# A change to a kernel

A Trainium2 kernel in raw Bass. Each change is traced through the code before it is run; then its result is given, and at the end why.

## The inputs

The reference program's inputs, by name, type and shape:

~~~text
L0_attn_a_x: float32 [4, 1024, 128]
L0_attn_a_w_wave: float32 [128, 24]
L0_attn_a_b_wave: float32 [24]
L0_attn_a_w_query: float32 [128, 128]
L0_attn_a_b_query: float32 [128]
L0_attn_a_key_weight: float32 [16]
L0_attn_a_w_se1: float32 [128, 32]
L0_attn_a_b_se1: float32 [32]
L0_attn_a_w_se2: float32 [32, 128]
L0_attn_a_b_se2: float32 [128]
L0_attn_a_w_out: float32 [128, 128]
L0_attn_b_W_in: float32 [128, 512]
L0_attn_b_W_A: float32 [256, 16]
L0_attn_b_W_B: float32 [256, 16]
L0_attn_b_W_C: float32 [256, 16]
L0_attn_b_W_out: float32 [256, 128]
L0_attn_b_norm_w: float32 [256]
L0_ffn_ln1_g: float32 [128]
L0_ffn_ln1_b: float32 [128]
L0_ffn_w_qkv: float32 [128, 384]
L0_ffn_b_qkv: float32 [384]
L0_ffn_w_o: float32 [128, 128]
L0_ffn_b_o: float32 [128]
L0_ffn_ln2_g: float32 [128]
L0_ffn_ln2_b: float32 [128]
L0_ffn_gate_w: float32 [128, 8]
L0_ffn_gate_b: float32 [8]
L0_ffn_W1: float32 [8, 128, 512]
L0_ffn_b1: float32 [8, 512]
L0_ffn_W2: float32 [8, 512, 128]
L0_ffn_b2: float32 [8, 128]
L1_attn_a_norm_w: float32 [128]
L1_attn_a_skip_w: float32 [256, 128]
L1_attn_a_in_w: float32 [256, 128]
L1_attn_a_conv_w: float32 [256, 4]
L1_attn_a_conv_b: float32 [256]
L1_attn_a_wd1: float32 [64, 256]
L1_attn_a_wd2: float32 [256, 64]
L1_attn_a_wd2_b: float32 [256]
L1_attn_a_wb: float32 [16, 256]
L1_attn_a_wc: float32 [16, 256]
L1_attn_a_A_log: float32 [256, 16]
L1_attn_a_W_D: float32 [256]
L1_attn_a_out_w: float32 [128, 256]
L1_attn_b_norm_w: float32 [128]
L1_attn_b_norm_b: float32 [128]
L1_attn_b_in_w: float32 [512, 128]
L1_attn_b_in_b: float32 [512]
L1_attn_b_conv_w: float32 [256, 1, 4]
L1_attn_b_conv_b: float32 [256]
L1_attn_b_xproj_w: float32 [33, 256]
L1_attn_b_A_log: float32 [16]
L1_attn_b_D: float32 [256]
L1_attn_b_out_w: float32 [128, 256]
L1_attn_b_out_b: float32 [128]
L1_ffn_gate_w: float32 [128, 8]
L1_ffn_gate_b: float32 [8]
L1_ffn_sw1: float32 [1, 128, 256]
L1_ffn_sb1: float32 [1, 256]
L1_ffn_sw2: float32 [1, 128, 128]
L1_ffn_sb2: float32 [1, 128]
L1_ffn_rw1: float32 [8, 128, 256]
L1_ffn_rb1: float32 [8, 256]
L1_ffn_rw2: float32 [8, 128, 128]
L1_ffn_rb2: float32 [8, 128]
L2_attn_a_attention_mask: int32 [4, 256]
L2_attn_a_ln_attn_g: float32 [128]
L2_attn_a_ln_attn_b: float32 [128]
L2_attn_a_Wq: float32 [128, 128]
L2_attn_a_bq: float32 [128]
L2_attn_a_Wk: float32 [128, 128]
L2_attn_a_bk: float32 [128]
L2_attn_a_Wv: float32 [128, 128]
L2_attn_a_bv: float32 [128]
L2_attn_a_ln_conv_g: float32 [128]
L2_attn_a_ln_conv_b: float32 [128]
L2_attn_a_conv_w: float32 [128, 32, 4]
L2_attn_a_conv_b: float32 [128]
L2_attn_a_ln_boom_g: float32 [128]
L2_attn_a_ln_boom_b: float32 [128]
L2_attn_a_Wb: float32 [512, 128]
L2_attn_a_bb: float32 [512]
L2_attn_a_Wu: float32 [128, 512]
L2_attn_a_bu: float32 [128]
L2_attn_b_W_qkv: float32 [384, 128]
L2_attn_b_b_qkv: float32 [384]
L2_attn_b_W_out: float32 [128, 128]
L2_attn_b_b_out: float32 [128]
L2_ffn_router_weight: float32 [16, 128]
L2_ffn_e_bias: float32 [16]
L2_ffn_gate_w: float32 [16, 64, 128]
L2_ffn_up_w: float32 [16, 64, 128]
L2_ffn_down_w: float32 [16, 128, 64]
L2_ffn_sh_gate_w: float32 [128, 128]
L2_ffn_sh_up_w: float32 [128, 128]
L2_ffn_sh_down_w: float32 [128, 128]
L3_attn_a_g_ln: float32 [128]
L3_attn_a_Wq: float32 [128, 128]
L3_attn_a_Wkv: float32 [128, 256]
L3_attn_a_Wo: float32 [128, 128]
L3_attn_b_Wq: float32 [128, 128]
L3_attn_b_Wk: float32 [128, 128]
L3_attn_b_Wv: float32 [128, 128]
L3_attn_b_Wo: float32 [128, 128]
L3_attn_b_Wg: float32 [16, 128]
L3_attn_b_bg: float32 [16]
L3_ffn_Wr: float32 [128, 32]
L3_ffn_br: float32 [32]
L3_ffn_Wg_s: float32 [128, 64]
L3_ffn_bg_s: float32 [64]
L3_ffn_Wu_s: float32 [128, 64]
L3_ffn_bu_s: float32 [64]
L3_ffn_Wd_s: float32 [64, 128]
L3_ffn_bd_s: float32 [128]
L3_ffn_Wg: float32 [32, 128, 64]
L3_ffn_bg: float32 [32, 64]
L3_ffn_Wu: float32 [32, 128, 64]
L3_ffn_bu: float32 [32, 64]
L3_ffn_Wd: float32 [32, 64, 128]
L3_ffn_bd: float32 [32, 128]
~~~

## The kernel

This version passes the check below. Parts that the changes do not touch are left out, as marked.

~~~python
from collections import namedtuple
from contextlib import ExitStack
import concourse.bass as bass
from concourse import mybir
F32 = mybir.dt.float32
BF16 = mybir.dt.bfloat16
I32 = mybir.dt.int32
U32 = mybir.dt.uint32
ALU = mybir.AluOpType
ACT = mybir.ActivationFunctionType
AX = mybir.AxisListType
BATCH, SEQ, C = 4, 1024, 128
TOKENS = BATCH * SEQ
TB = 512
# ... lines 15 to 22 left out
def norm(nc, name, src, dst, eps, center=True, gain=None, shift=None):
    nt = len(src)
    with ExitStack() as ctx:
# ... lines 26 to 66 left out
        def _(act):
# ... lines 68 to 71 left out
            with act.Fori(0, NTB // 2) as i:
# ... lines 73 to 80 left out
                for j in range(2):
                    act.wait_ge(s.var, i * 2 + j + 1)
                    act.wait_ge(s.rstd_ready, i * 2 + j + 1)
                    nc.scalar.activation(std[:, j, :], var_ps[:, j, :], ACT.Sqrt,
                                         bias=eps_col[:]).then_inc(s.std_ready, 1)
                if n_par:
                    for j in range(2):
# ... lines 88 to 90 left out
                        for t in range(nt):
                            nc.scalar.activation(dst[t][:, tok], dst[t][:, tok], ACT.Identity,
                                                 scale=par[:, 0, t:t + 1] if gain is not None else 1.0,
                                                 bias=par[:, 1, t:t + 1] if shift is not None else 0.0)
# ... lines 95 to 122 left out
def moe(nc, name, kind, h, x, w):
    cfg = MOE[kind]
    E, F, shared, glu = cfg["E"], cfg["F"], cfg["shared"], cfg["glu"]
    n_routed = E * F // 128
    tiles = ([-1] if shared else []) + list(range(n_routed))
    NT = len(tiles)
# ... lines 129 to 131 left out
    with ExitStack() as ctx:
# ... lines 133 to 217 left out
        def _(pe):
            pe.wait_ge(s.consts, CONSTS)
            pe.wait_ge(s.loads, 16 * len(loads))
            with pe.Fori(0, NTB) as b:
# ... lines 222 to 227 left out
                def project(n):
                    t = tiles[n]
                    rows = shared if t < 0 else 128
                    pe.wait_ge(s.gated_ready, b * NT + n + 1)
                    nc.tensor.matmul(gate_ps[0:rows, n % 2, :], sa[:] if t < 0 else wa[:, t, :], hb[:],
                                     start=True, stop=True).then_inc(s.gate, 1)
                    if glu:
                        pe.wait_ge(s.hid1_ready, b * NT + n + 1)
                        nc.tensor.matmul(up_ps[0:rows, n % 2, :], sbb[:] if t < 0 else wb[:, t, :], hb[:],
                                         start=True, stop=True).then_inc(s.up, 1)
# ... lines 238 to 243 left out
                def down(n):
# ... lines 245 to 247 left out
                    last = n == NT - 1
# ... lines 249 to 270 left out
        def _(act):
# ... lines 272 to 275 left out
            with act.Fori(0, NTB) as b:
                act.wait_ge(s.out_read, b + 1)
                nc.scalar.activation(hb[:], h[:, bass.ds(b * TB, TB)], ACT.Copy).then_inc(s.copied, 1)
                def gate(n):
# ... lines 280 to 283 left out
                    bias = 0.0
                    if t < 0 and shared_bias:
                        bias = bsa[0:rows, :]
                    elif t >= 0 and has_bias:
                        bias = ba[:, t:t + 1]
                    nc.scalar.activation(gated[0:rows, n % 2, :], gate_ps[0:rows, n % 2, :],
                                         ACT.Silu if glu else ACT.Relu, bias=bias).then_inc(s.gated_ready, 1)
                if kind in ("L0", "L1"):
                    act.wait_ge(s.route, b + 1)
                    nc.scalar.activation(rt[:], lg[:], ACT.Exp).then_inc(s.expd, 1)
# ... lines 294 to 299 left out
                nc.scalar.activation(wT[:], route_ps[0:E, :], ACT.Copy).then_inc(s.wt, 1)
# ... lines 301 to 303 left out
        def _(dve):
# ... lines 305 to 309 left out
            with dve.Fori(0, NTB) as b:
                CH = {"L0": 10, "L1": 9, "L2": 24, "L3": 7}[kind]
                links = [0]
                def link(ins):
                    links[0] += 1
                    ins.then_inc(s.chain, 1)
                    dve.wait_ge(s.chain, b * CH + links[0])
# ... lines 317 to 337 left out
                if kind in ("L0", "L1"):
                    link(add)
                    link(V.tensor_reduce(small[:, 0, :], lg[:], AX.X, ALU.max))
                    tt(lg[:], lg[:], wide(small[:, 0, :]), ALU.subtract).then_inc(s.route, 1)
# ... lines 342 to 354 left out
                elif kind == "L3":
# ... lines 356 to 358 left out
                    for q in range(SUB):
                        last = V.max(top8[:, q, :], rt[:, q, :])
                    link(last)
                    dve.nop(nofuse=True)
                    for q in range(SUB):
                        last = V.match_replace(rw[:, q, :], top8[:, q, :], rt[:, q, :], -1.0)
# ... lines 365 to 396 left out
                for n, t in enumerate(tiles):
# ... lines 398 to 401 left out
                    bias = 0.0
                    if t < 0 and shared_bias:
                        bias = bsb[0:rows, :]
                    elif t >= 0 and has_bias and glu:
                        bias = bb[:, t:t + 1]
                    if t < 0:
                        V.scalar_tensor_tensor(out=hid[0:rows, n % 2, :], in0=up_ps[0:rows, n % 2, :], scalar=bias,
# ... lines 409 to 413 left out
                    if glu:
                        V.scalar_tensor_tensor(out=hid1[:, n % 2, :], in0=up_ps[:, n % 2, :], scalar=bias,
# ... lines 416 to 418 left out
                    routed = n - (1 if shared else 0)
# ... lines 420 to 430 left out
                if shared and w.get("bias_sd") is not None:
# ... lines 432 to 436 left out
HEADS, DH = 16, 8
PARTS = 3
STACK = PARTS * PARTS * DH
MAXROW = 96
NEG = -1.0e30
def attention_inputs(nc, name, h, scratch, v_all, w):
    inter, bias = w["interleaved"], w.get("bq") is not None
    with ExitStack() as ctx:
# ... lines 445 to 447 left out
        v_ps = ctx.enter_context(nc.psum_tensor(f"{name}_v_ps", [128, TB], F32))
# ... lines 449 to 456 left out
        part = [sb(f"part{n}", [128, 2, TB], BF16) for n in range(PARTS)]
# ... lines 458 to 460 left out
        if bias:
            loads += [(bqk[:, 0:1], column(w["bq"])), (bqk[:, 1:2], column(w["bk"]))]
            if inter:
# ... lines 464 to 466 left out
        OUT = 16 * 2 * PARTS
        block = ctx.enter_context(nc.Block())
        @block.sync
        def _(sp):
            sp.sem_inc(s.written, 1)
            with nc.allow_non_contiguous_dma("biases, one value per partition"):
                for to, source in loads:
                    sp.dma_start(to, source).then_inc(s.loads, 16)
            with sp.Fori(0, BATCH) as b:
                for j in range(2):
                    for n, ready in enumerate((s.part1, s.part2, s.part3)):
                        sp.wait_ge(ready, b * 2 + j + 2)
                        for z in range(2):
                            if inter:
                                to = scratch[z, n, bass.ds(b * HEADS + j * 8, 8)].rearrange(
                                    "e d (u t) -> (d u) e t", u=16)
                                source = part[n][:, z, :].rearrange("p (e t) -> p e t", e=8)
                            else:
                                to = scratch[z, n, bass.ds(b * HEADS, HEADS)].rearrange(
                                    "e d p -> (e d) p")[:, j * TB:(j + 1) * TB]
                                source = part[n][:, z, :]
                            sp.dma_start(to, source).then_inc(s.written, 16)
            sp.wait_ge(s.written, OUT * NTB + 1)
        @block.gpsimd
        def _(pool):
# ... lines 492 to 494 left out
            with pool.Fori(0, BATCH) as b:
                for j in range(2):
# ... lines 497 to 499 left out
                    nc.gpsimd.tensor_tensor(rest[:], full[:], part[0][:], ALU.subtract).then_inc(s.rest_ready, 1)
# ... lines 501 to 503 left out
                    nc.gpsimd.tensor_tensor(rest2[:], rest[:], part[1][:], ALU.subtract).then_inc(s.rest2_ready, 1)
        @block.tensor
        def _(pe):
            pe.wait_ge(s.loads, 16 * len(loads))
            with pe.Fori(0, BATCH) as b:
                for j in range(2):
# ... lines 510 to 516 left out
                    if inter:
# ... lines 518 to 528 left out
        def _(act):
# ... lines 530 to 532 left out
            with act.Fori(0, BATCH) as b:
                for j in range(2):
                    k = b * 2 + j
                    act.wait_ge(s.v_read, k + 1)
                    nc.scalar.activation(hb[:], h[:, bass.ds(b * SEQ + j * TB, TB)], ACT.Copy).then_inc(s.copied, 1)
# ... lines 538 to 540 left out
                    for z in range(2):
                        a = nc.scalar.activation(full[:, z, :], qk_ps[:, z, :], ACT.Identity,
                                                 bias=bqk[:, z:z + 1] if bias else 0.0)
# ... lines 544 to 546 left out
                    nc.scalar.activation(part[0][:], full[:], ACT.Copy).then_inc(s.part1, 1)
        @block.vector
        def _(dve):
# ... lines 550 to 553 left out
            with dve.Fori(0, BATCH) as b:
                for j in range(2):
                    k = b * 2 + j
                    dve.wait_ge(s.v, k + 1)
                    if inter:
                        to = v_all[:, bass.ds(b * HEADS + j * 8, 8), :, 0:DH]
                        source = v_ps[:].rearrange("p (e k d) -> p e k d", e=8, k=8)
                        more = bv[:, 0:64].rearrange("p (k d) -> p k d", k=8).unsqueeze(1).to_broadcast([128, 8, 8, DH])
                        v = nc.vector.tensor_tensor(to, source, more, ALU.add)
                    else:
                        for q in range(4):
                            to = v_all[:, bass.ds(b * HEADS, HEADS), j * 4 + q, 0:DH]
                            source = v_ps[:, q * 128:(q + 1) * 128].rearrange("p (h d) -> p h d", d=DH)
                            if bias:
                                v = nc.vector.tensor_tensor(to, source, bv[:].rearrange("p (h d) -> p h d", d=DH),
                                                            ALU.add)
                            else:
                                v = nc.vector.tensor_copy(to, source)
# ... lines 572 to 578 left out
def attention(nc, name, scratch, v_all, target, w):
    causal, inter = w["causal"], w["interleaved"]
    GROUPS = BATCH * HEADS // 4
    SCALE = float(DH) ** -0.5
    with ExitStack() as ctx:
# ... lines 584 to 587 left out
        s_ps = ps("s_ps", [128, 2, 2, TB])
        max_ps = ps("max_ps", [128, 2, TB])
        o_ps = ps("o_ps", [128, TB])
        y_ps = ps("y_ps", [128, TB])
        qs = sb("qs", [128, 2, 4, SEQ], BF16)
        ks = sb("ks", [128, 2, 4, SEQ], BF16)
        vg = sb("vg", [128, 2, 4, 8, DH + 1])
        prob = sb("prob", [128, 2, 2, TB])
        halves = sb("halves", [128, 2, 16, 2])
        nmax = sb("nmax", [128, 16])
        nrest = sb("nrest", [128, 16])
        nrest2 = sb("nrest2", [128, 16])
        nparts = sb("nparts", [128, 16, PARTS], BF16)
        wo = sb("wo", [128, 4, 128])
        bo = sb("bo", [128, 1])
        total = sb("total", [128, 128])
        ident_bf = sb("ident_bf", [128, 128], BF16)
        zero_bf = sb("zero_bf", [128, TB], BF16)
        o_sb = sb("o_sb", [128, TB])
        inv = sb("inv", [128, TB])
        on = sb("on", [128, TB])
        mask_k = sb("mask_k", [128, 896], BF16) if causal else None
        mask_q = sb("mask_q", [128, 896], BF16) if causal else None
        s = semaphores(nc, name, "loads consts ones stacks0 stacks1 stack_used mx mx_read chain rows_ps rows vg_ready "
                                 "sc prob_ready pv o_copied sums inv_ready on_ready y y_read zeroed")
        stacks = (s.stacks0, s.stacks1)
        bias = w.get("bo") is not None
        LOADS = 16 * (16 + bias)
        STACKS = 16 * 4 * 6
        def units(half):
            return [(j, p) for j in range(4) for p in range(4) if not (causal and half == 0 and p >= 2)]
# ... lines 619 to 624 stand in the diff
        @block.sync
        def _(sp):
            with nc.allow_non_contiguous_dma("rows of heads of 8"):
                for g in range(4):
                    for j in range(4):
                        r = (4 * g + j) * DH
                        if g == 0 and j == 0:
                            sp.wait_ge(s.zeroed, 3)
                        sp.dma_start(wo[32 * j:32 * j + DH, g, :], w["wo"][r:r + DH, :]).then_inc(s.loads, 16)
                if bias:
                    sp.dma_start(bo[:], column(w["bo"])).then_inc(s.loads, 16)
            sp.sem_inc(s.stack_used, 2)
            with sp.Fori(0, GROUPS // 2) as i:
                for z in range(2):
                    sp.wait_ge(s.stack_used, i * 2 + z + 1)
                    for j in range(4):
                        head = bass.ds(i * 8 + z * 4 + j, 1)
                        for n in range(PARTS):
                            r = n * PARTS * DH
                            sp.dma_start(qs[r:r + 24, z, j, :],
                                         scratch[0, n:n + 1, head].rearrange("n e d p -> (n e) d p").to_broadcast(
                                             [PARTS, DH, SEQ])).then_inc(stacks[z], 16)
                            sp.dma_start(ks[r:r + 24, z, j, :],
                                         scratch[1, :, head].rearrange("n e d p -> (n e) d p")).then_inc(stacks[z], 16)
        @block.gpsimd
        def _(pool):
            pool.memset(wo[:], 0.0).then_inc(s.zeroed, 1)
            pool.memset(qs[:], 0.0).then_inc(s.zeroed, 1)
# ... lines 653 to 657 left out
            if causal:
                pool.memset(mask_k[:], 0.0).then_inc(s.consts, 1)
                pool.memset(mask_q[:], 0.0).then_inc(s.consts, 1)
                n = 5
            pool.wait_ge(s.consts, n)
            pool.affine_select(out=total[:].rearrange("p (j d) -> p j d", j=4), in_=total[:].rearrange(
                "p (j d) -> p j d", j=4), compare_op=ALU.not_equal, fill=1.0, base=-DH,
                pattern=[[-32, 4], [0, 32]], channel_multiplier=1).then_inc(s.consts, 1)
            pool.affine_select(out=ident_bf[:], in_=ident_bf[:], compare_op=ALU.not_equal, fill=1.0, base=0,
                               pattern=[[-1, 128]], channel_multiplier=1).then_inc(s.consts, 1)
            if causal:
                pool.affine_select(out=mask_k[:], in_=mask_k[:], compare_op=ALU.is_ge, fill=NEG, base=-384,
                                   pattern=[[1, 896]], channel_multiplier=-1).then_inc(s.consts, 1)
                pool.affine_select(out=mask_q[:], in_=mask_q[:], compare_op=ALU.is_ge, fill=NEG, base=384,
                                   pattern=[[-1, 896]], channel_multiplier=1).then_inc(s.consts, 1)
            pool.sem_inc(s.vg_ready, 2)
            with pool.Fori(0, GROUPS // 2) as i:
                for z in range(2):
                    pool.wait_ge(s.stack_used, i * 2 + z + 1)
                    nc.gpsimd.tensor_copy(vg[:, z], v_all[:, bass.ds(i * 8 + z * 4, 4)]).then_inc(s.vg_ready, 1)
        CONSTS = 9 if causal else 5
        @block.tensor
        def _(pe):
            pe.wait_ge(s.consts, CONSTS)
            pe.wait_ge(s.ones, 1)
# ... lines 683 to 692 stand in the diff
                    off = (q % 4) * 128
                    nc.tensor.matmul(out, ident_bf[:], mask_q[:, 384 - off:896 - off], start=True, stop=False)
# ... lines 695 to 715 stand in the diff
                    if diagonal:
                        off = (kt % 4) * 128
                        nc.tensor.matmul(s_ps[:, n % 2, e, :], ident_bf[:], mask_k[:, 384 - off:896 - off],
                                         start=True, stop=False)
                    mm = nc.tensor.matmul(s_ps[:, n % 2, e, :], ks[0:MAXROW + PARTS, z, j, kt * 128:(kt + 1) * 128],
# ... lines 721 to 843 stand in the diff
    add = outs[0].get("add", False)
    slots = 4 if n_out % 2 == 0 else 2
    with ExitStack() as ctx:
        def sb(n, shape):
            return ctx.enter_context(nc.sbuf_tensor(f"{name}_{n}", shape, F32))
        out_ps = ctx.enter_context(nc.psum_tensor(f"{name}_ps", [128, slots, TB], F32))
        weights = sb("weights", [128, n_out, nk, 128])
        bias = sb("bias", [128, n_out])
        s = semaphores(nc, name, "loads product taken")
        loads = []
        for n, o in enumerate(outs):
            o["rows"] = o["w"][0].shape[-1]
            for k in range(nk):
                kr = o["w"][k].shape[0]
                loads.append((weights[0:kr, n, k, 0:o["rows"]], o["w"][k]))
            if o.get("bias") is not None:
                loads.append((bias[0:o["rows"], n:n + 1], column(o["bias"])))
        block = ctx.enter_context(nc.Block())
        @block.sync
        def _(sp):
            with nc.allow_non_contiguous_dma("biases, one value per partition"):
                for to, source in loads:
                    sp.dma_start(to, source).then_inc(s.loads, 16)
        @block.tensor
        def _(pe):
            pe.wait_ge(s.loads, 16 * len(loads))
            with pe.Fori(0, BATCH) as b:
                for j in range(2):
                    tok = bass.ds(b * SEQ + j * TB, TB)
                    for n, o in enumerate(outs):
# ... lines 874 to 878 left out
                            mm = nc.tensor.matmul(out_ps[0:o["rows"], m % slots, :],
                                                  weights[0:kr, n, k, 0:o["rows"]], src[k][0:kr, tok],
                                                  start=(k == 0), stop=(k == nk - 1))
                        mm.then_inc(s.product, 1)
        def take(engine, compute):
            engine.sem_inc(s.taken, slots)
            engine.wait_ge(s.loads, 16 * len(loads))
            with engine.Fori(0, BATCH) as b:
                for j in range(2):
                    tok = bass.ds(b * SEQ + j * TB, TB)
                    for n, o in enumerate(outs):
# ... lines 890 to 894 left out
        if add:
            @block.vector
            def _(dve):
                def compute(n, o, dst, ps):
                    if o.get("bias") is None:
                        return nc.vector.tensor_tensor(dst, dst, ps, ALU.add)
                    return nc.vector.scalar_tensor_tensor(out=dst, in0=ps, scalar=bias[0:o["rows"], n:n + 1],
                                                          in1=dst, op0=ALU.add, op1=ALU.add)
                take(dve, compute)
        else:
            @block.scalar
            def _(act):
                def compute(n, o, dst, ps):
                    return nc.scalar.activation(
                        dst, ps, o.get("func", ACT.Identity),
                        bias=bias[0:o["rows"], n:n + 1] if o.get("bias") is not None else 0.0)
                take(act, compute)
    release(nc, s)
def causal_conv(nc, name, tiles, weight, shift):
    nt, taps = len(tiles), 4
    with ExitStack() as ctx:
# ... lines 916 to 920 left out
        s = semaphores(nc, name, "loads first chain summed done")
# ... lines 922 to 928 left out
        def _(act):
            act.wait_ge(s.loads, 32)
            with act.Fori(0, BATCH) as b:
                tok = bass.ds(b * SEQ, SEQ)
                for t in range(nt):
                    nc.scalar.activation(acc[:, t % 2], tiles[t][:, tok], ACT.Identity, bias=bt[:, t:t + 1],
                                         scale=wt[:, t, taps - 1:taps]).then_inc(s.first, 1)
                for t in range(nt):
                    act.wait_ge(s.summed, b * nt + t + 1)
                    act.nop(nofuse=True)
                    nc.scalar.activation(tiles[t][:, tok], acc[:, t % 2], ACT.Silu).then_inc(s.done, 1)
                    act.wait_ge(s.done, b * nt + t + 1)
        @block.vector
        def _(dve):
            dve.wait_ge(s.loads, 32)
            with dve.Fori(0, BATCH) as b:
                for t in range(nt):
                    dve.wait_ge(s.first, b * nt + t + 1)
                    for k in range(1, taps):
# ... lines 948 to 951 left out
                        if k < taps - 1:
                            v.then_inc(s.chain, 1)
                            dve.wait_ge(s.chain, b * (nt * 2) + t * 2 + k)
                    v.then_inc(s.summed, 1)
    release(nc, s)
def pointwise(nc, name, steps):
    s = semaphores(nc, name, "loads step")
    with ExitStack() as ctx:
        scalars, loads = {}, []
        for n, st in enumerate(steps):
# ... lines 962 to 966 left out
        def _(sp):
            with nc.allow_non_contiguous_dma("one value per partition"):
                for to, source in loads:
                    sp.dma_start(to, source).then_inc(s.loads, 16)
        @block.vector
        def _(dve):
            if loads:
                dve.wait_ge(s.loads, 16 * len(loads))
            with dve.Fori(0, BATCH) as b:
                tok = bass.ds(b * SEQ, SEQ)
                for n, st in enumerate(steps):
# ... lines 978 to 986 left out
def grouped_conv(nc, name, h, target, weight, shift):
    with ExitStack() as ctx:
        def sb(n, shape):
            return ctx.enter_context(nc.sbuf_tensor(f"{name}_{n}", shape, F32))
        ps = ctx.enter_context(nc.psum_tensor(f"{name}_ps", [128, 2, TB], F32))
# ... lines 992 to 1007 left out
        def _(pe):
            pe.wait_ge(s.loads, 80)
            with pe.Fori(0, BATCH) as b:
# ... lines 1011 to 1019 left out
        def _(dve):
            dve.sem_inc(s.taken, 2)
            dve.wait_ge(s.loads, 80)
            with dve.Fori(0, BATCH) as b:
                for j in range(2):
                    tok = bass.ds(b * SEQ + j * TB, TB)
                    dve.wait_ge(s.product, b * 2 + j + 1)
                    nc.vector.scalar_tensor_tensor(out=target[:, tok], in0=ps[:, j, :], scalar=bt[:],
                                                   in1=target[:, tok], op0=ALU.add, op1=ALU.add).then_inc(s.taken, 1)
    release(nc, s)
def pooled_mix(nc, name, q, k, v, target):
    with ExitStack() as ctx:
# ... lines 1032 to 1034 left out
        inv = sb("inv", [128, SEQ])
# ... lines 1036 to 1040 left out
        def _(pool):
            pool.iota(count[:], pattern=[[1, SEQ]], base=1, channel_multiplier=0).then_inc(s.consts, 1)
            pool.memset(one[:], 1.0).then_inc(s.consts, 1)
        @block.vector
        def _(dve):
# ... lines 1046 to 1049 left out
            V.reciprocal(inv[:], t1[:]).then_inc(s.setup, 1)
            dve.wait_ge(s.setup, 2)
            with dve.Fori(0, BATCH) as b:
                tok = bass.ds(b * SEQ, SEQ)
                steps = (
                    lambda: V.tensor_tensor_scan(t1[:], one[:], q[:, tok], 0.0, ALU.mult, ALU.add),
                    lambda: V.tensor_tensor(t1[:], t1[:], inv[:], ALU.mult),
                    lambda: V.tensor_tensor(t1[:], t1[:], k[:, tok], ALU.mult),
                    lambda: V.tensor_tensor_scan(t2[:], one[:], t1[:], 0.0, ALU.mult, ALU.add),
                    lambda: V.tensor_tensor(t2[:], t2[:], inv[:], ALU.mult),
                    lambda: V.tensor_tensor(t2[:], t2[:], v[:, tok], ALU.mult),
                    lambda: V.tensor_tensor(target[:, tok], target[:, tok], t2[:], ALU.add),
                )
                for n, step in enumerate(steps):
# ... lines 1064 to 1066 left out
def mean_gate(nc, name, xc, gate, w_c):
    with ExitStack() as ctx:
# ... lines 1069 to 1099 left out
        def _(act):
            act.sem_inc(s.c_ready, 2)
            act.sem_inc(s.g_ready, 2)
            with act.Fori(0, BATCH) as b:
                for j in range(2):
                    act.wait_ge(s.c_product, b * 2 + j + 1)
                    nc.scalar.activation(c[:, j, :], c_ps[:, j, :], ACT.Copy).then_inc(s.c_ready, 1)
# ... lines 1107 to 1111 left out
def selective_scan(nc, name, u, b_rows, c_rows, y, delta=None, a_log=None, decay_rows=None):
    N, NT = 16, 2
    shared_decay = decay_rows is not None
    with ExitStack() as ctx:
# ... lines 1116 to 1118 left out
        y_ps = ctx.enter_context(nc.psum_tensor(f"{name}_y_ps", [128, NT, 2, TB], F32))
# ... lines 1120 to 1125 left out
        hs = sb("hs", [128, SEQ])
        hc = sb("hc", [128, 2, SEQ])
        s = semaphores(nc, name, "loads consts a_step rows rows_read decay_ready bu_ready state hc_ready summed y_read")
        R = 3 if shared_decay else 2
# ... lines 1130 to 1152 left out
        def _(pe):
# ... lines 1154 to 1165 left out
            with pe.Fori(0, BATCH) as b:
                repeat(b, 0)
                for n in range(N):
                    if n + 1 < N:
                        repeat(b, n + 1)
                    for t in range(NT):
                        k = n * NT + t
                        pe.wait_ge(s.hc_ready, b * K + k + 3)
                        if n == 0:
                            pe.wait_ge(s.y_read, b * NT + t + 1)
# ... lines 1176 to 1180 left out
        def _(act):
# ... lines 1182 to 1189 left out
            with act.Fori(0, BATCH) as b:
                for n in range(N):
# ... lines 1192 to 1199 left out
                    if not shared_decay:
                        for t in range(NT):
# ... lines 1202 to 1204 left out
                            nc.scalar.activation(decay[:, k % 2], delta[t][:, bass.ds(b * SEQ, SEQ)], ACT.Exp,
                                                 scale=a_col[:, t, n:n + 1]).then_inc(s.decay_ready, 1)
# ... lines 1207 to 1309 left out
def gated_linear_attention(nc, name, q, k, v, gate, y):
    NT = 8
    with ExitStack() as ctx:
# ... lines 1313 to 1315 left out
        y_ps = ctx.enter_context(nc.psum_tensor(f"{name}_y_ps", [128, 2, TB], F32))
# ... lines 1317 to 1435 left out
SUBS = TB // 128
def wave_attention_weights(nc, name, h, rows, attn, index, p):
    WH, H, S = 3 * WAVE_HEADS, WAVE_HEADS, SAMPLES
    with ExitStack() as ctx:
# ... lines 1440 to 1458 left out
        sc = sb("sc", [128, SUBS * H, S])
        first = sb("first", [128, 1])
# ... lines 1461 to 1522 left out
        def _(dve):
# ... lines 1524 to 1536 left out
            with dve.Fori(0, BATCH) as b:
                for j in range(2):
# ... lines 1539 to 1557 left out
                    for f, (scale, shift) in enumerate(((15.0, 1.0), (16.0, 0.0), (9.5, 0.5))):
                        last = V.tensor_scalar(wave_f[:, f], wave_f[:, f], scale, shift, ALU.mult, ALU.add)
# ... lines 1560 to 1583 left out
                    for q in range(SUBS):
                        last = tt(sc[:, q * H:(q + 1) * H, :], rel[:, q].unsqueeze(1).to_broadcast([128, H, S]),
# ... lines 1586 to 1614 left out
def wave_gather(nc, name, rows, attn, index, out):
    NT, H, S = TOKENS // 128, WAVE_HEADS, SAMPLES
# ... lines 1617 to 1685 left out
    s = semaphores(nc, name, "done")
# ... lines 1687 to 1722 left out
def program(nc, a, x_dram, out_dram, stages):
    with ExitStack() as ctx:
# ... lines 1725 to 1732 left out
        scratch = nc.dram_tensor("heads", (2, PARTS, BATCH * HEADS, DH, SEQ), BF16, kind="Internal").ap()
        for n in stages:
            if n in (1, 3):
                p = sub_params(a, "L0_ffn_")
                norm(nc, f"n{n}", [x], [xn], 1e-5)
                with ExitStack() as inner:
                    h = inner.enter_context(nc.sbuf_tensor(f"h{n}", [128, TOKENS], F32))
                    v_all = inner.enter_context(nc.sbuf_tensor(f"v{n}", [128, BATCH * HEADS, 8, DH + 1], F32))
# ... lines 1741 to 1751 left out
            if n == 0:
                p = sub_params(a, "L0_attn_a_")
                norm(nc, f"n{n}", [x], [xn], 1e-5)
                with ExitStack() as inner:
                    tile = lambda m, r=128: inner.enter_context(nc.sbuf_tensor(f"{m}{n}", [r, TOKENS], F32))
                    o = tile("o")
                    rows = nc.dram_tensor("rows", (TOKENS, C), F32, kind="Internal").ap()
# ... lines 1759 to 1789 left out
            if n == 4:
                p = sub_params(a, "L1_attn_a_")
                norm(nc, f"n{n}", [x], [xn], 1e-5)
                with ExitStack() as inner:
# ... lines 1794 to 1804 left out
                    with ExitStack() as rows_ctx:
                        rows = {c: rows_ctx.enter_context(nc.sbuf_tensor(f"rows_{c}{n}", [16, TOKENS], F32))
# ... lines 1807 to 1864 left out
            if n == 10:
                p = sub_params(a, "L2_attn_b_")
                norm(nc, f"n{n}", [x], [xn], 1e-5)
                with ExitStack() as inner:
                    v_all = inner.enter_context(nc.sbuf_tensor(f"v{n}", [128, BATCH * HEADS, 8, DH + 1], F32))
# ... lines 1870 to 1874 left out
            if n == 12:
# ... lines 1876 to 1878 left out
                with ExitStack() as inner:
                    v_all = inner.enter_context(nc.sbuf_tensor(f"v{n}", [128, BATCH * HEADS, 8, DH + 1], F32))
# ... lines 1881 to 1943 left out
~~~

## The check

Each version is built for the chip and then run in the instruction-level simulator with its race detector on. The run must end, and the outputs must be finite and agree with the reference within bounds. A version can fail by a data race, a semaphore race, a deadlock, NaN or inf, wrong values, a read of memory that it has not written, or a refusal by the build. The simulator fills memory that was never written with NaN and refuses most reads of bytes that still belong to an earlier tile.

## Change 1, to the kernel above

~~~diff
--- before.py
+++ after.py
@@ -619,6 +619,10 @@
         def maxima(half):
             return [(j, half * 4 + q, kh) for j in range(4) for q in range(4) for kh in range(2)
                     if not (causal and kh == 1 and half == 0)]
+        def shared(half, n):
+            nm = len(maxima(1 - half))
+            return min(nm, -(-nm * (n + 1) // (len(units(half)) - 4)))
+        SUMS_AT, PROJECT_AT = (1, 4)
         NU = len(units(0)) + len(units(1))
         NM = len(maxima(0)) + len(maxima(1))
         block = ctx.enter_context(nc.Block())
@@ -683,10 +687,10 @@
             pe.wait_ge(s.loads, LOADS)
             nc.tensor.matmul(o_ps[:], zero_bf[:, 0:128], zero_bf[:], start=True, stop=True).then_inc(
                 s.pv, 1)
-            def maximum(i, z, half, n):
+            def maximum(G, z, half, n):
                 j, q, kh = maxima(half)[n]
                 k = n + (len(maxima(0)) if half else 0)
-                pe.wait_ge(s.mx_read, (i * 2 + z) * NM + k + 1)
+                pe.wait_ge(s.mx_read, G * NM + k + 1)
                 out = max_ps[:, n % 2, :]
                 diagonal = causal and kh == q // 4
                 if diagonal:
@@ -695,21 +699,20 @@
                 nc.tensor.matmul(out, qs[0:STACK, z, j, q * 128:(q + 1) * 128],
                                  ks[0:STACK, z, j, kh * TB:(kh + 1) * TB],
                                  start=not diagonal, stop=True).then_inc(s.mx, 1)
-            def turn(i, z, half, j2):
-                k = (i * 2 + z) * 4 + half * 2 + j2
+            def turn(G, half, j2):
                 if j2 == 0:
-                    pe.wait_ge(s.chain, ((i * 2 + z) * 2 + half) * 5 + 5)
-                pe.wait_ge(s.rows, k + 1)
+                    pe.wait_ge(s.chain, (G * 2 + half) * 5 + 5)
+                pe.wait_ge(s.rows, (G * 2 + half) * 2 + j2 + 1)
                 for jj in range(2):
                     for q in range(4):
                         mm = nc.tensor.matmul(max_ps[MAXROW:MAXROW + PARTS, jj, q * 128:(q + 1) * 128],
                                               nparts[:, (j2 * 2 + jj) * 4 + q, :], ident_bf[:],
                                               start=True, stop=True)
                 mm.then_inc(s.rows_ps, 1)
-            def scores(i, z, half, n):
+            def scores(G, z, half, n):
                 j, p = units(half)[n]
                 k = n + (len(units(0)) if half else 0)
-                pe.wait_ge(s.prob_ready, (i * 2 + z) * NU + k + 1)
+                pe.wait_ge(s.prob_ready, G * NU + k + 1)
                 for e in range(2):
                     kt = 2 * p + e
                     diagonal = causal and kt // 4 == half
@@ -721,123 +724,186 @@
                                           qs[0:MAXROW + PARTS, z, j, half * TB:(half + 1) * TB],
                                           start=not diagonal, stop=True)
                 mm.then_inc(s.sc, 1)
-            def values(i, z, half, n):
+            def values(G, z, half, n):
                 j, p = units(half)[n]
                 k = n + (len(units(0)) if half else 0)
-                pe.wait_ge(s.prob_ready, (i * 2 + z) * NU + k + 3)
+                pe.wait_ge(s.prob_ready, G * NU + k + 3)
                 if n == 0:
-                    pe.wait_ge(s.o_copied, (i * 2 + z) * 2 + half + 1)
+                    pe.wait_ge(s.o_copied, G * 2 + half + 1)
                 last_pair = max(pp for jj, pp in units(half) if jj == j)
                 for e in range(2):
                     mm = nc.tensor.matmul(o_ps[32 * j:32 * j + DH + 1, :], vg[:, z, j, 2 * p + e, :],
                                           prob[:, n % 2, e, :], start=(p == 0 and e == 0),
                                           stop=(p == last_pair and e == 1), skip_group_check=True)
                 mm.then_inc(s.pv, 1)
-            def project(i, z, half):
-                k = (i * 2 + z) * 2 + half
-                pe.wait_ge(s.o_copied, k + 2)
-                pe.wait_ge(s.y_read, k + 1)
+            def sums(it):
+                pe.wait_ge(s.o_copied, it + 2)
+                pe.wait_ge(s.y_read, it + 1)
                 nc.tensor.matmul(y_ps[:], total[:], o_sb[:], start=True, stop=True).then_inc(s.sums, 1)
-                pe.wait_ge(s.on_ready, k + 2)
-            def project2(i, z, half, g):
+            def project(it, g):
+                pe.wait_ge(s.on_ready, it + 2)
                 nc.tensor.matmul(y_ps[:], wo[:, g, :], on[:], start=True, stop=True).then_inc(s.y, 1)
-            def maximum_pass(i, z, half):
-                for n in range(len(maxima(half))):
-                    maximum(i, z, half, n)
-                for j2 in range(2):
-                    turn(i, z, half, j2)
-            with pe.Fori(0, GROUPS // 4) as b:
+            def operands(b, g):
+                pe.wait_ge(stacks[g % 2], (b * 2 + g // 2 + 1) * STACKS)
+                pe.wait_ge(s.vg_ready, b * 4 + g + 3)
+            def half_step(b, g, half, first, last):
+                G, z = b * 4 + g, g % 2
+                it = G * 2 + half
+                nu = len(units(half))
+                next_half, next_z, next_G = 1 - half, (z + half) % 2, G + half
+                done = 0
+                pe.wait_ge(s.rows, it * 2 + 2)
+                for n in range(nu):
+                    scores(G, z, half, n)
+                    if n == 0:
+                        pe.wait_ge(s.rows, it * 2 + 3)
+                    if n >= 1:
+                        values(G, z, half, n - 1)
+                    if n == 0 and not last and half == 1:
+                        operands(b, g + 1)
+                    while not last and done < shared(half, n):
+                        maximum(next_G, next_z, next_half, done)
+                        done += 1
+                    if n == SUMS_AT and not first:
+                        sums(it - 1)
+                    if n == PROJECT_AT and not first:
+                        project(it - 1, g if half else (g + 3) % 4)
+                    if n >= nu - 2 and not last:
+                        turn(next_G, next_half, n - (nu - 2))
+                values(G, z, half, nu - 1)
+            operands(0, 0)
+            for n in range(len(maxima(0))):
+                maximum(0, 0, 0, n)
+            for j2 in range(2):
+                turn(0, 0, j2)
+            for g in range(4):
+                for half in range(2):
+                    half_step(0, g, half, first=g + half == 0, last=False)
+            with pe.Fori(1, BATCH - 1) as b:
                 for g in range(4):
-                    i, z = b * 2 + g // 2, g % 2
-                    pe.wait_ge(stacks[z], (i + 1) * STACKS)
-                    pe.wait_ge(s.vg_ready, i * 2 + z + 3)
                     for half in range(2):
-                        maximum_pass(i, z, half)
-                        pe.wait_ge(s.rows, (i * 2 + z) * 4 + half * 2 + 3)
-                        n_units = len(units(half))
-                        for n in range(n_units + 1):
-                            if n < n_units:
-                                scores(i, z, half, n)
-                            if n >= 1:
-                                values(i, z, half, n - 1)
-                        project(i, z, half)
-                        project2(i, z, half, g)
-                    pe.sem_inc(s.stack_used, 1)
+                        half_step(b, g, half, first=False, last=False)
+            for g in range(4):
+                for half in range(2):
+                    half_step(BATCH - 1, g, half, first=False, last=g == 3 and half == 1)
+            sums(GROUPS * 2 - 1)
+            project(GROUPS * 2 - 1, 3)
         @block.scalar
         def _(act):
             act.sem_inc(s.rows, 1)
             act.sem_inc(s.prob_ready, 2)
             act.sem_inc(s.o_copied, 1)
             act.wait_ge(s.consts, CONSTS)
-            with act.Fori(0, GROUPS // 2) as i:
+            def rows(G, z, half, j2):
+                act.wait_ge(s.rows_ps, (G * 2 + half) * 2 + j2 + 1)
+                nc.scalar.activation(qs[MAXROW:MAXROW + PARTS, z, 2 * j2:2 * j2 + 2, half * TB:(half + 1) * TB],
+                                     max_ps[MAXROW:MAXROW + PARTS, :, :], ACT.Copy).then_inc(s.rows, 1)
+            def half_step(G, z, half, last):
+                nu = len(units(half))
+                base = G * NU + (len(units(0)) if half else 0)
+                for n in range(nu):
+                    act.wait_ge(s.sc, base + n + 1)
+                    act.wait_ge(s.pv, base + n)
+                    nc.scalar.activation(prob[:, n % 2], s_ps[:, n % 2], ACT.Exp,
+                                         scale=SCALE).then_inc(s.prob_ready, 1)
+                    if n >= nu - 2 and not last:
+                        rows(G + half, (z + half) % 2, 1 - half, n - (nu - 2))
+                act.wait_ge(s.pv, base + nu + 1)
+                if half == 1:
+                    act.sem_inc(s.stack_used, 1)
+                act.wait_ge(s.on_ready, G * 2 + half + 1)
+                nc.scalar.activation(o_sb[:], o_ps[:], ACT.Copy).then_inc(s.o_copied, 1)
+            for j2 in range(2):
+                rows(0, 0, 0, j2)
+            with act.Fori(0, GROUPS // 2 - 1) as i:
                 for z in range(2):
                     for half in range(2):
-                        for j2 in range(2):
-                            act.wait_ge(s.rows_ps, (i * 2 + z) * 4 + half * 2 + j2 + 1)
-                            nc.scalar.activation(
-                                qs[MAXROW:MAXROW + PARTS, z, 2 * j2:2 * j2 + 2, half * TB:(half + 1) * TB],
-                                max_ps[MAXROW:MAXROW + PARTS, :, :], ACT.Copy).then_inc(s.rows, 1)
-                        n_units = len(units(half))
-                        for n in range(n_units):
-                            k = (i * 2 + z) * NU + n + (len(units(0)) if half else 0)
-                            act.wait_ge(s.sc, k + 1)
-                            act.wait_ge(s.pv, k)
-                            nc.scalar.activation(prob[:, n % 2], s_ps[:, n % 2], ACT.Exp,
-                                                 scale=SCALE).then_inc(s.prob_ready, 1)
-                        k = (i * 2 + z) * NU + n_units + (len(units(0)) if half else 0)
-                        act.wait_ge(s.pv, k + 1)
-                        act.wait_ge(s.inv_ready, (i * 2 + z) * 2 + half + 1)
-                        nc.scalar.activation(o_sb[:], o_ps[:], ACT.Copy).then_inc(s.o_copied, 1)
+                        half_step(i * 2 + z, z, half, last=False)
+            for z in range(2):
+                for half in range(2):
+                    half_step(GROUPS - 2 + z, z, half, last=z == 1 and half == 1)
         @block.vector
         def _(dve):
             dve.sem_inc(s.mx_read, 2)
-            dve.sem_inc(s.inv_ready, 1)
             dve.sem_inc(s.on_ready, 1)
             dve.sem_inc(s.y_read, 1)
             dve.wait_ge(s.loads, LOADS)
             V = nc.vector
             dve.wait_ge(s.zeroed, 3)
             V.memset(ks[MAXROW:MAXROW + PARTS], 1.0).then_inc(s.ones, 1)
-            with dve.Fori(0, BATCH) as b:
+            def maximum(G, half, n):
+                j, q, kh = maxima(half)[n]
+                k = G * NM + n + (len(maxima(0)) if half else 0)
+                dve.wait_ge(s.mx, k + 1)
+                V.reduce_max(halves[:, 0, j * 4 + q % 4, kh:kh + 1], max_ps[:, n % 2, :],
+                             AX.X).then_inc(s.mx_read, 1)
+            def split_maxima(G, half):
+                it = G * 2 + half
+                dve.wait_ge(s.mx_read, (G + half) * NM + (0 if half else len(maxima(0))) + 2)
+                hs = halves[:, 0, :, 0:1 if causal and half == 0 else 2]
+                V.tensor_reduce(nmax[:], hs, AX.X, ALU.max, negate=True).then_inc(s.chain, 1)
+                dve.wait_ge(s.chain, it * 5 + 1)
+                V.tensor_copy(nparts[:, :, 0], nmax[:]).then_inc(s.chain, 1)
+                dve.wait_ge(s.chain, it * 5 + 2)
+                V.tensor_tensor(nrest[:], nmax[:], nparts[:, :, 0], ALU.subtract).then_inc(s.chain, 1)
+                dve.wait_ge(s.chain, it * 5 + 3)
+                V.tensor_copy(nparts[:, :, 1], nrest[:]).then_inc(s.chain, 1)
+                dve.wait_ge(s.chain, it * 5 + 4)
+                V.tensor_tensor(nparts[:, :, 2], nrest[:], nparts[:, :, 1], ALU.subtract).then_inc(s.chain, 1)
+            def normalise(it):
+                dve.wait_ge(s.sums, it + 1)
+                V.reciprocal(inv[:], y_ps[:]).then_inc(s.inv_ready, 1)
+                dve.wait_ge(s.inv_ready, it + 1)
+                V.tensor_tensor(on[:], o_sb[:], inv[:], ALU.mult).then_inc(s.on_ready, 1)
+            def add_output(b, g, half):
+                it = (b * 4 + g) * 2 + half
+                dve.wait_ge(s.y, it + 1)
+                if inter:
+                    to = target[:, bass.ds(b * SEQ, SEQ)].rearrange("p (t u) -> p u t", u=16)[
+                        :, 8 * half:8 * half + 8, :]
+                    source = y_ps[:].rearrange("p (u t) -> p u t", u=8)
+                else:
+                    to = target[:, bass.ds(b * SEQ + half * TB, TB)]
+                    source = y_ps[:]
+                if bias and g == 0:
+                    V.scalar_tensor_tensor(out=to, in0=source, scalar=bo[:], in1=to, op0=ALU.add,
+                                           op1=ALU.add).then_inc(s.y_read, 1)
+                else:
+                    V.tensor_tensor(to, to, source, ALU.add).then_inc(s.y_read, 1)
+            def half_step(b, g, half, first, last):
+                G = b * 4 + g
+                it = G * 2 + half
+                done = 0
+                for n in range(len(units(half))):
+                    while not last and done < shared(half, n):
+                        maximum(G + half, 1 - half, done)
+                        done += 1
+                    if n == SUMS_AT and not first:
+                        normalise(it - 1)
+                    if n == PROJECT_AT and not first:
+                        if half:
+                            add_output(b, g, 0)
+                        elif g:
+                            add_output(b, g - 1, 1)
+                        else:
+                            add_output(b - 1, 3, 1)
+                if not last:
+                    split_maxima(G + half, 1 - half)
+            for n in range(len(maxima(0))):
+                maximum(0, 0, n)
+            split_maxima(0, 0)
+            for g in range(4):
+                for half in range(2):
+                    half_step(0, g, half, first=g + half == 0, last=False)
+            with dve.Fori(1, BATCH - 1) as b:
                 for g in range(4):
-                    i, z = b * 2 + g // 2, g % 2
                     for half in range(2):
-                        it = (i * 2 + z) * 2 + half
-                        nm = len(maxima(half))
-                        for n, (j, q, kh) in enumerate(maxima(half)):
-                            k = (i * 2 + z) * NM + n + (len(maxima(0)) if half else 0)
-                            dve.wait_ge(s.mx, k + 1)
-                            V.reduce_max(halves[:, 0, j * 4 + q % 4, kh:kh + 1], max_ps[:, n % 2, :],
-                                         AX.X).then_inc(s.mx_read, 1)
-                        k = (i * 2 + z) * NM + nm + (len(maxima(0)) if half else 0)
-                        dve.wait_ge(s.mx_read, k + 2)
-                        hs = halves[:, 0, :, 0:1 if causal and half == 0 else 2]
-                        V.tensor_reduce(nmax[:], hs, AX.X, ALU.max, negate=True).then_inc(s.chain, 1)
-                        dve.wait_ge(s.chain, it * 5 + 1)
-                        V.tensor_copy(nparts[:, :, 0], nmax[:]).then_inc(s.chain, 1)
-                        dve.wait_ge(s.chain, it * 5 + 2)
-                        V.tensor_tensor(nrest[:], nmax[:], nparts[:, :, 0], ALU.subtract).then_inc(s.chain, 1)
-                        dve.wait_ge(s.chain, it * 5 + 3)
-                        V.tensor_copy(nparts[:, :, 1], nrest[:]).then_inc(s.chain, 1)
-                        dve.wait_ge(s.chain, it * 5 + 4)
-                        V.tensor_tensor(nparts[:, :, 2], nrest[:], nparts[:, :, 1], ALU.subtract).then_inc(s.chain, 1)
-                        dve.wait_ge(s.sums, it + 1)
-                        V.reciprocal(inv[:], y_ps[:]).then_inc(s.inv_ready, 1)
-                        dve.wait_ge(s.inv_ready, it + 2)
-                        V.tensor_tensor(on[:], o_sb[:], inv[:], ALU.mult).then_inc(s.on_ready, 1)
-                        dve.wait_ge(s.y, it + 1)
-                        if inter:
-                            to = target[:, bass.ds(b * SEQ, SEQ)].rearrange("p (t u) -> p u t", u=16)[
-                                :, 8 * half:8 * half + 8, :]
-                            source = y_ps[:].rearrange("p (u t) -> p u t", u=8)
-                        else:
-                            to = target[:, bass.ds(b * SEQ + half * TB, TB)]
-                            source = y_ps[:]
-                        if bias and g == 0:
-                            V.scalar_tensor_tensor(out=to, in0=source, scalar=bo[:], in1=to, op0=ALU.add,
-                                                   op1=ALU.add).then_inc(s.y_read, 1)
-                        else:
-                            V.tensor_tensor(to, to, source, ALU.add).then_inc(s.y_read, 1)
+                        half_step(b, g, half, first=False, last=False)
+            for g in range(4):
+                for half in range(2):
+                    half_step(BATCH - 1, g, half, first=False, last=g == 3 and half == 1)
+            normalise(GROUPS * 2 - 1)
+            add_output(BATCH - 1, 3, 1)
     release(nc, s)
 def project(nc, name, src, outs):
     n_out, nk = len(outs), len(src)
~~~

### Trace

1. The hunks, in order.
   - Hunk 1 adds `shared(half, n)` (how many maxima of the next half-step have been issued by unit n) and `SUMS_AT, PROJECT_AT = (1, 4)`.
   - Hunk 2 re-indexes PE `maximum` by G: `mx_read`, `max_ps`, `qs`, `ks`.
   - Hunk 3 re-indexes `turn` and `scores`: `chain`, `rows`, `rows_ps`, `prob_ready`.
   - Hunk 4, PE: `values`, split `sums`/`project`, `operands`, a pipelined `half_step`, peeled first and last batch. `stack_used` leaves PE.
   - Hunk 4, ACT: `rows` for the next half-step inside the Exp loop, `stack_used` incremented here, `o_sb` copy gated by `on_ready`.
   - Hunk 4, DVE: maxima one half-step ahead, `split_maxima`, `normalise`, `add_output` one step late. The initial `inv_ready` increment goes.

2. Counts. Non-causal: 16 units and 32 maxima per half, NU=32, NM=64. `shared` is ceil(32(n+1)/12): 3 at n=0, 32 at n=11. Causal half 0: 8 units feeding 32 maxima, 8(n+1), complete at n=3. Causal half 1: 16 units feeding 16 maxima, complete by n=11. All maxima therefore precede the first turn at nu-2 (6 or 14). Every unit and maxima count is even, so `n % 2` continues the bank alternation across steps.

3. `maximum` in PE waits `G * NM + k + 1`. With 2 initial increments, that means read k-2 is done, the last user of that bank. At it=0, k=0: 1 is met. At G=5, half 1, k=32: 353 of 2+351. Does the next pass overwrite rows that ACT still has to read? `rows` starts at 1, and after both copies of step it holds it*2+3. PE waits exactly `it * 2 + 3` after scores 0 and before any maximum. Scores 0 uses j=0, written by the j2=0 copy, covered by `it * 2 + 2`. Closed.

4. `turn` writes partitions 96:99 of both `max_ps` banks. j2=0 waits chain it'*5+5. `split_maxima` first waits `mx_read` at (G+half)*NM + (0 or len0) + 2: half 0 gives G*NM+len0+2, half 1 gives (G+1)*NM+2, both all reads complete. j2=1 waits for the first ACT copy at it'*2+2. Thus PE writing and ACT reading of these banks are ordered here.

5. Do turns deadlock against ACT? PE at nu-2: scores nu-2, values nu-3, turn 0. ACT: Exp nu-2, rows 0, Exp nu-1, rows 1. PE at nu-1: scores nu-1 (needs Exp nu-3), values nu-2 (needs Exp nu-2), turn 1 (needs rows 0). Each need was issued earlier on the other queue. Values nu-1 follows Exp nu-1, which waits `pv` base+nu-1, given by values nu-3. No cycle.

6. Overwrite of `nparts`: PE reads it in turns at the end of step it. DVE rewrites it at the end of step it+1, after waits on `mx` of maxima issued after those turns. The Trainium skill's TensorE page says matmuls complete in program order, so the reads are over. `halves` is rewritten only after DVE passed chain +1, the end of the reduction that reads it.

7. `o_ps`, `o_sb`. Values 0 waits `o_copied` it+1, initial 1 plus it copies: the preceding copy is complete. ACT copies after all `pv` and `on_ready` ≥ it+1, initial 1 plus normalise(it-1), which waited for sums(it-1). So both readers of the old `o_sb` are finished. At it=0 the value is 1 and met; at it=31 it is 32, from normalise(30) in that same step at n=1.

8. `y_ps`. In step it, sums(it-1) waits `o_copied` it+1 and `y_read` it (initial 1 plus add_output through it-2, done in step it-1 at n=4). Normalise(it-1) waits `sums` it. The removed initial increment matches `inv_ready` ≥ (it-1)+1. Project(it-1) waits `on_ready` it+1 before overwriting `y_ps`, and DVE issued that multiply only after the reciprocal finished. Add waits `y` it. Matrix selection: half 1 uses g, half 0 uses (g+3)%4, the group of it-1. The DVE cases (b,g,0), (b,g-1,1), (b-1,3,1) name the same step.

9. Can DVE and PE block at n=1 and n=4? Both issue maxima up to the same `shared` count, then sums/normalise, then project/add. In causal half 0, at n=4 maxima are complete; add follows project; the split follows; PE turn at n=6 waits for it. Both orders agree. The end: sums(31), project(31,3) against normalise(31), add_output(3,3,1), it=31. Closed.

10. Read-modify-write of `target` by add(it) after add(it-2), same engine. The VectorE page warns that DRAIN does not protect such a read. Add(it) waits `y`; sums(it) had waited `y_read` it+1, which includes add(it-1). Ordered.

11. Operands. At half 1, n=0, `operands(b, g + 1)` precedes maxima of G+1. For g=3 it takes stack 0 at (b*2+3)*384, the first group of batch b+1, and `vg_ready` b*4+7 = 2 plus copies for groups 0 through b*4+4. This needs `stack_used` G+2, from ACT at the end of G-1, before PE's half 1 of G. No cycle.

12. Is ACT's `stack_used` too early? It follows `pv` base+nu+1, all values of G; the initial zero matmul supplies the 1. Scores and maxima of G were issued before on PE, hence complete. The maxima already running ahead read the other z. The DMA into `qs` touches partitions 0:72 and ACT rows 96:99, so the copy for G+1 is disjoint. ACT's writes to (z, half) of G+2 follow scores of G that it waited for through `sc`. SP's initial 2 precedes ACT's first increment through the stack loads.

13. Exp: `prob[:, n % 2]` is rewritten after values n-2; scores n waits Exp n-2 before reusing `s_ps`. ACT's loop covers G=0..13, then 14 and 15, and its next z is (z+half)%2; only the final half omits rows. PE and DVE cover batch 0, 1..2, 3 with `Fori(1, BATCH - 1)` taken as an end bound; other uses start at 0 and do not distinguish. The eight PSUM banks (4+2+1+1) and all SBUF tensors are unchanged.

14. Weighing: the riskiest new access is the early maximum into `max_ps` after the turns, closed by `pe.wait_ge(s.rows, it * 2 + 3)`. The riskiest moved release is `stack_used`, closed by the full `pv` wait. The residual doubt is the builder's handling of a nonzero loop start and `b - 1`. No fault follows from the printed lines, so the forecast is a pass.

Verdict before the run: it passes the check (chance of passing: 84 in 100).

### Result

The version passed the check.

## Why change 1 passed

A near version failed with a data race:

~~~text
RaceCondition: Single-core race (core 0)
READ(a1_ks) without proper synchronization with prior op WRITE(a1_ks) that updates a1_stacks1 to 32, but this READ only waited on a1_stacks1 >= 0 since its last clear or decrement (72 increments before that are not counted). The prior op is SDMA packets on HWDGE queue of SP (qSPDynamicHW) engines 0,1,2 (#117 on engine 0).
[cut]
~~~

From that version to this one:

~~~diff
--- before.py
+++ after.py
@@ -760,5 +760,5 @@
                     if n >= 1:
                         values(G, z, half, n - 1)
-                    if n == 1 and not last and half == 1:
+                    if n == 0 and not last and half == 1:
                         operands(b, g + 1)
                     while not last and done < shared(half, n):
@@ -772,6 +772,4 @@
                         turn(next_G, next_half, n - (nu - 2))
                 values(G, z, half, nu - 1)
-                if half == 1:
-                    pe.sem_inc(s.stack_used, 1)
             operands(0, 0)
             for n in range(len(maxima(0))):
@@ -812,4 +810,6 @@
                         rows(G + half, (z + half) % 2, 1 - half, n - (nu - 2))
                 act.wait_ge(s.pv, base + nu + 1)
+                if half == 1:
+                    act.sem_inc(s.stack_used, 1)
                 act.wait_ge(s.on_ready, G * 2 + half + 1)
                 nc.scalar.activation(o_sb[:], o_ps[:], ACT.Copy).then_inc(s.o_copied, 1)
~~~

It could most easily have broken where the maxima of the next group read stacks still being loaded. In `half_step` with `half == 1`, `next_G` is G+1 and `next_z` is the other slot. At n=0 the `while` loop already issues `maximum(next_G, next_z, next_half, done)`: 3 maxima non-causal, 2 causal. Each reads `qs` and `ks` in that slot. The line `if n == 0 and not last and half == 1:` runs `operands(b, g + 1)` before that loop, so PE first waits for `(b * 2 + g // 2 + 1) * STACKS`. For group 1 that is 384 on `stacks1`, all 24 transfers.

The near version tested `n == 1`, so the maxima of n=0 came before any wait. Its message fits: a read of `a1_ks` had waited only for `a1_stacks1 >= 0` against the write that raises it to 32. That write is likely the first `ks` transfer, second in the issue order after `qs`. The diff also moves the `stack_used` increment from PE, where no wait for the last values matmul stood before it, to ACT after its `pv` wait. That guards the reuse of a `vg` slot by GpSimd's later copy, and the message does not report it.

The message reports the missing wait, and the Trainium skill's DMA page gives the rule: data has landed only at the full completion count, so the wait for that count must come before the first read. The old kernel waited before `maximum_pass`.

The trace in hindsight. Step 11 decided it: "`operands(b, g + 1)` precedes maxima of G+1", with 384 per group recounted correctly. Step 14 ranked the early write to `max_ps` as the riskiest new access, while the near run failed on the stack read of step 11. Step 13 took `Fori(1, BATCH - 1)` as an end bound, a guess the printed lines do not fix; the pass agrees with batches 1 and 2 in the loop, and with `b - 1`, for the simulator. Behaviour on a chip is not run.

To carry over. When work for the next group is pulled into the current group's loop, find the earliest trip that reads the next slot and check that the wait for its full DMA count is issued before that read, even when it is off by one trip.
